# A change to a kernel

A Trainium2 kernel in raw Bass. Each change is traced through the code before it is run; then its result is given, and at the end why.

## The inputs

From the reference program:

~~~python
kernel_name = 'mk_adaln_ffn_d2_seqx_r4_0a4ad8'
~~~

The reference program's inputs, by name, type and shape:

~~~text
x: float32 [32, 64, 1024]
itok_B_0_15: int32 [32]
itok_B_2_6: int32 [32]
L0_cond_weights: float32 [16, 64, 64]
L0_ffn_W_base: float32 [1024, 1024]
L0_ffn_b_base: float32 [1024]
L0_ffn_enc0: float32 [32, 1024]
L0_ffn_enc1: float32 [8, 1024]
L0_ffn_coefs0: float32 [3, 1024, 32]
L0_ffn_coefs1: float32 [3, 1024, 8]
L0_ffn_mask0: bool [3, 1024, 32]
L0_ffn_mask1: bool [3, 1024, 8]
L1_cond_W_gate: float32 [2752, 1024]
L1_cond_W_up: float32 [2752, 1024]
L1_cond_W_down: float32 [1024, 2752]
L1_cond_A_gate: float32 [1, 16, 16, 1024]
L1_cond_B_gate: float32 [1, 16, 2752, 16]
L1_cond_A_up: float32 [1, 16, 16, 1024]
L1_cond_B_up: float32 [1, 16, 2752, 16]
L1_cond_A_down: float32 [1, 16, 16, 2752]
L1_cond_B_down: float32 [1, 16, 1024, 16]
L1_ffn_weight: float32 [1024, 1024]
L1_ffn_bias: float32 [1024]
~~~

## The kernel

This version passes the check below. Parts that the changes do not touch are left out, as marked.

~~~python
from contextlib import ExitStack
import concourse.bass as bass
from concourse import mybir
F32 = mybir.dt.float32
F32R = mybir.dt.float32r
U8 = mybir.dt.uint8
ALU = mybir.AluOpType
ACT = mybir.ActivationFunctionType
P = 128
H = 1024
KC = H // P
F = 2752
PT = 3
# ... lines 14 to 17 left out
G = 512
S = 64
NB = 32
NG = NB * S // G
# ... lines 22 to 25 left out
STACK = 3 * RL
# ... lines 27 to 31 left out
SPLIT_X, SPLIT_W, SPLIT_REM, SPLIT_GU, SPLIT_BD = 0, 4, 12, 13, 55
# ... lines 33 to 50 left out
START = 1
CONSTS = 4
S1_BANKS = ((0, 2), (2, 4), (4, 6))
OUT_BANKS = (0, 1, 2, 6, 7, 3, 4, 5)
X1_BANKS = {True: (6, 7, 0, 1, 0, 1, 2, 0), False: (6, 7, 0, 1, 2, 3, 0, 1)}
BESIDE = {0: ("B", 0), 1: ("B", 1), 2: ("B", 2), 3: ("AG", 0), 4: ("AU", 1), 5: ("REM", None), 6: ("G0", None)}
WEIGHT_BANKS = 2
# ... lines 58 to 66 left out
def build_layers(nc, x, cond_index, lora_index, cond_w, W_base, b_base, enc0, enc1, coefs, masks, fourier, scratch,
                 W_gate, W_up, W_down, A_gate, B_gate, A_up, B_up, A_down, B_down, sign_w, bias, identity,
                 own_batch, out):
    with ExitStack() as ctx:
        def sb(name, shape, dtype):
            return ctx.enter_context(nc.sbuf_tensor(name, shape, dtype))
        def sem(name):
            return ctx.enter_context(nc.semaphore(name))
        with ExitStack() as early:
            def early_sb(name, shape, dtype=F32):
                return early.enter_context(nc.sbuf_tensor(name, shape, dtype))[:]
# ... lines 78 to 88 left out
        with ExitStack() as late:
            late.enter_context(nc.sbuf_tensor("below_out", [P, 2 * KC * G + 7168], F32))
            out_sb = late.enter_context(nc.sbuf_tensor("out_sb", [P, G // 32, P], F32))
        x1 = sb("x1", [P, 2, KC, G], F32R)
        hidden = sb("hidden", [P, 9216], F32R)
# ... lines 94 to 100 stand in the diff
        split = sb("split", [P, SPLIT_SLOTS, 2, H], F32R)
        lora_b_rem = sb("lora_b_rem", [P, 3, 2, P], F32R)
        mix = sb("mix", [P, 2, 3, P], F32R)
        mixed = turned[:].rearrange("p (s k t) -> p s k t", s=2, k=KC)
        signs = turned[:].rearrange("p (m o) -> p m o", m=KC)
# ... lines 106 to 111 left out
        nat = sb("nat", [P, NAT_SLOTS, H], F32)
        nat_a = sb("nat_a", [P, 2, 4, 256], F32)
        nat_b = sb("nat_b", [P, 2, 4, 2, PT * RANK], F32)
        nat_b_rem = sb("nat_b_rem", [P, 2, 2, 2, RANK], F32)
        nat_ad = sb("nat_ad", [P, 4, 96], F32)
        nat_c = sb("nat_c", [P, 4, P], F32)
        acc = sb("acc", [P, 10, G], F32)
        gated = sb("gated", [P, G], F32)
        act_f = sb("act_f", [P, G], F32)
        own_sb = sb("own_sb", [P, GB + 4], F32)
        b_col = sb("b_col", [P, KC], F32)
        bias_col = sb("bias_col", [P, KC], F32)
        out_halves = [out_sb[:], nat_down[:].rearrange("p a b -> p (a b)")[:, 0:G // 32 * P]
                      .rearrange("p (n c) -> p n c", c=P)]
        ps = ctx.enter_context(nc.psum_tensor("ps", [P, 8, 512], F32))
        ident_in, const_in, const_set = sem("ident_in"), sem("const_in"), sem("const_set")
        coef_in, enc_in = sem("coef_in"), sem("enc_in")
        table_in = [sem(f"table_in{i}") for i in range(4)]
        base_in = [sem(f"base_in{i}") for i in range(BASE_SLOTS)]
        kept_step, wsum_done, g_psum, g_read = sem("kept_step"), sem("wsum_done"), sem("g_psum"), sem("g_read")
        base_turned, w_psum, w_added = sem("base_turned"), sem("w_psum"), sem("w_added")
        w_stored = [sem(f"w_stored{u}") for u in range(KC)]
        nat_full = [sem(f"nat_full{i}") for i in range(NAT_SLOTS)]
        nat_c_full = [sem(f"nat_c_full{p}") for p in range(4)]
        nat_down_full, nat_b_full = sem("nat_down_full"), sem("nat_b_full")
        nat_a_full = [sem("nat_a_full0"), sem("nat_a_full1")]
        nat_b_rem_full, nat_ad_full, nat_sign_full = sem("nat_b_rem_full"), sem("nat_ad_full"), sem("nat_sign_full")
        pool_passed = sem("pool_passed")
        plain_hi, plain_lo = sem("plain_hi"), sem("plain_lo")
        piece_turned, piece_hi, piece_lo = sem("piece_turned"), sem("piece_hi"), sem("piece_lo")
        mix_hi, mix_lo = sem("mix_hi"), sem("mix_lo")
        mixed_psum, mixed_hi, mixed_lo = sem("mixed_psum"), sem("mixed_hi"), sem("mixed_lo")
# ... lines 144 to 150 stand in the diff
        gate_psum, up_psum = sem("gate_psum"), sem("up_psum")
        gate_read, up_read = sem("gate_read"), sem("up_read")
# ... lines 153 to 158 stand in the diff
        block = ctx.enter_context(nc.Block())
        def nat_slot(g, n):
            return (NAT_UNITS * g + n) % NAT_SLOTS
        def nat_filled(g, q, n):
            return (PART_UNITS // NAT_SLOTS * q + (NAT_UNITS * g + n) // NAT_SLOTS + 1) * 128
        def is_last(q):
            return isinstance(q, int) and q == NQ - 1
        def piece_number(g, q, c):
# ... lines 167 to 172 stand in the diff
                for dst, src in ((b_col, b_base), (bias_col, bias)):
                    for hq in range(4):
                        with nc.allow_non_contiguous_dma(reason="1024 words, once"):
                            sp.dma_start(dst[32 * hq:32 * hq + 32, :], src.rearrange("(q k h) -> q h k", q=4, k=KC)[hq])\
                              .then_inc(const_in, 16)
            base_rows = W_base.rearrange("(oq u oo) (hq c) -> u hq oo oq c", oq=4, u=KC, hq=4)
            def load_base(u):
                if u >= BASE_SLOTS:
                    sp.wait_ge(base_turned, u - BASE_SLOTS + 1)
                for hq in range(4):
                    sp.dma_start(base[32 * hq:32 * hq + 32, u % BASE_SLOTS], base_rows[u, hq])\
                      .then_inc(base_in[u % BASE_SLOTS], 16)
            x_rows = x.rearrange("(n p) c -> n p c", p=P)
            part_rows = [a[0:FB, :].rearrange("(q fq ff j) (hq c) -> q ff fq j hq c", q=NQ, fq=4, j=PT, hq=4)
                         for a in (W_gate, W_up)]
            rest_rows = [a[FB:F, :].rearrange("(fq ff) (hq c) -> hq ff fq c", fq=2, hq=4) for a in (W_gate, W_up)]
            sign_rows = sign_w.rearrange("(b u o) (hq c) -> u hq o b c", u=KC, b=4, hq=4)
# ... lines 190 to 194 left out
            def free_nat(g, q, n):
                if n >= NAT_GU + 3:
                    name = ("nextG0", "nextU0", "nextG1", "U1", "G2", "U2")[n - NAT_GU - 3]
                    if n >= NAT_GU + 6:
                        sp.wait_ge(piece_turned, piece_number(g, q, first_of(name) + 2))
                    elif isinstance(q, int) and q == 0:
                        sp.wait_ge(piece_turned, piece_number(g, 0, first_of(name.removeprefix("next")) + 2))
                    else:
                        sp.wait_ge(piece_turned, piece_number(g, q - 1, first_of(name) + 2))
                elif n >= 3:
                    kind, what = before[n]
                    if kind == "plain":
                        sp.wait_ge(plain_lo, 12 * g + what + 1)
                    else:
                        sp.wait_ge(piece_turned, piece_number(g, 0, first_of(what) + 2))
            def nat_quadrant(g, hq, n):
                return nat[32 * hq:32 * hq + 32, nat_slot(g, n), :].rearrange("p (b c) -> p b c", b=4)
            def load_gate_up(g, q, n, part, k):
                free_nat(g, q, n)
                for hq in range(4):
                    src = part_rows[k % 2][bass.ds(part, 1), :, :, k // 2, hq, :].rearrange("a f b c -> (a f) b c")
                    sp.dma_start(nat_quadrant(g, hq, n), src).then_inc(nat_full[nat_slot(g, n)], 32)
            def load_down(part):
                for fq in range(4):
                    sp.dma_start(nat_down[32 * fq:32 * fq + 32],
                                 down_rows[bass.ds(part, 1), fq].rearrange("a h b c -> (a h) b c"))\
                      .then_inc(nat_down_full, 16)
            def load_sign_part(g, q):
                if not isinstance(q, int):
                    sp.wait_ge(piece_turned, piece_number(g, q - 1, first_of("Sq") + 2))
                elif q == 0:
                    sp.wait_ge(piece_turned, piece_number(g, 0, first_of("AU") + 2))
                else:
                    before_last = (NQ - 2, "Sq") if q == 6 else (NQ - 1, "S6")
                    sp.wait_ge(piece_turned, piece_number(g, before_last[0], first_of(before_last[1]) + 2))
                for hq in range(4):
# ... lines 231 to 237 stand in the diff
                    free_nat(g, 0, n)
                elif ahead is not None:
                    sp.wait_ge(piece_turned, piece_number(ahead, NQ - 1, first_of(("U1", "G2", "U2")[p]) + 2))
                sp.dma_start(nat[:, nat_slot(g, n), :], x_rows[4 * g + p]).then_inc(nat_full[nat_slot(g, n)], 128)
            def load_weight(g, u):
                n = NAT_W + u
# ... lines 244 to 255 stand in the diff
                    sp.dma_start(nat_down[32 * quadrant:32 * quadrant + 32, :, 0:32], down_rest[quadrant % 2])\
                      .then_inc(nat_down_full, 16)
            def load_part(g, q):
# ... lines 259 to 263 left out
                sp.wait_ge(piece_turned, piece_number(g, q, first_of("D2") + 2))
                load_down(q + 1)
                load_gate_up(g, q, NAT_GU + PART_UNITS + 2, q + 1, 2)
            def group(g):
                free_nat(g, 0, NAT_REM)
                for t in range(2):
                    for hq in range(4):
                        sp.dma_start(nat_quadrant(g, hq, NAT_REM)[:, 2 * t:2 * t + 2, :], rest_rows[t][hq])\
# ... lines 272 to 274 left out
                sp.wait_ge(out_stored[1], 64 * (START + g))
# ... lines 276 to 278 left out
                with sp.Fori(1, NQ - 1) as q:
# ... lines 280 to 285 left out
            sp.dma_start(act_f[:, 0:P], identity).then_inc(ident_in, 16)
            sp.dma_start(own_sb[:], own_batch).then_inc(ident_in, 16)
            for p in range(3):
                load_x(0, p)
            for i in range(2):
                sp.dma_start(coef[i], coefs[i].rearrange("e (p c) r -> p e (c r)", c=KC)).then_inc(coef_in, 16)
                sp.dma_start(coef_mask[i], masks[i].rearrange("e (p c) r -> p e (c r)", c=KC)).then_inc(coef_in, 16)
            load_x(0, 3)
            for n in range(3):
                sp.dma_start(enc[R0 * n:R0 * n + R0, :], enc0).then_inc(enc_in, 16)
                sp.dma_start(enc[3 * R0 + R1 * n:3 * R0 + R1 * n + R1, :], enc1).then_inc(enc_in, 16)
            table_rows = fourier.rearrange("(p c) n -> p c n", c=KC)
            for i in range(4):
                sp.dma_start(table[:, 2 * i:2 * i + 2], table_rows[:, 2 * i:2 * i + 2]).then_inc(table_in[i], 16)
            for u in range(BASE_SLOTS):
                load_base(u)
            for semaphore in out_stored:
                sp.sem_inc(semaphore, 64 * START)
# ... lines 304 to 306 left out
            sp.wait_ge(plain_lo, 4)
            for slot in range(NAT_SLOTS):
                sp.sem_inc(nat_full[slot], 128 * sum(nat_slot(0, n) == slot for n in range(NAT_W, NAT_W + KC)))
            for g in range(NG - 1):
# ... lines 311 to 313 left out
                load_x(g + 1, 3, g)
                load_weight(g + 1, 0)
                load_weight(g + 1, 1)
                store(g)
# ... lines 318 to 326 stand in the diff
                      for a in (B_gate, B_up)]
            b_rest = [a[0, :, FB:F, :].rearrange("a (fq ff) r -> a ff fq r", fq=2) for a in (B_gate, B_up)]
            ad_rows = A_down[0, :, :, 0:FB].rearrange("a r (q fq c) -> q a fq r c", q=NQ, fq=4)
            ad_last = A_down[0, :, :, FB:F].rearrange("a r (fq c) -> a fq r c", fq=2)
# ... lines 331 to 341 left out
            def load_a(index, a, slot):
                for b, i in enumerate(index):
                    pool.dma_start(nat_a[b % 2::2, slot, b // 2, :],
                                   a[0, bass.ds(i, 1)].rearrange("a r (hq c) -> hq (a r) c", hq=4))\
# ... lines 346 to 375 left out
            def group(g):
                index = chosen(lora_index, g)
                wait(piece_lo, START + LOW_PIECES * g)
                load_a(index, A_gate, 0)
                wait(piece_turned, PIECES * g)
                load_a(index, A_up, 1)
                load_b(index, 0)
# ... lines 383 to 389 stand in the diff
                load_ad(index, 0)
                with pool.Fori(0, NQ - 1) as q:
                    wait_turned(g, q - 1, "nextB", 3)
                    load_b(index, q + 1)
# ... lines 394 to 399 left out
            for g in range(NG - 1):
# ... lines 401 to 405 left out
            group(NG - 1)
        HALVES = ((slice(0, P // 2), slice(0, G // 2)), (slice(P // 2, P), slice(G // 2, G)))
        def rest_columns(kind):
            return lora_b_rem[:, kind].rearrange("p t (n f) -> p (t n) f", n=2)[:, 0::3, :]
        def rank_bank_pair(j):
            return ps[:, RANK_BANKS + j, 0:256].rearrange("p (s t) -> p s t", s=2)
        def rank_bank(row, word):
            return ps[row:row + 64, RANK_BANKS:RANK_BANKS + 4, P * word:P * word + P]
        def bank_of(c):
            return ps[:, T_BANK + c % 2, :]
        def down(s, m):
            return down_later[:, s, m - 1, :] if m else down_first[:, s, :]
# ... lines 418 to 422 left out
        def sign_target(u, half):
            return signs[:, 4 * half:4 * half + 4, bass.ds(P * u, P)]
        @block.scalar
        def _(act):
            def copy(dst, src):
                return act.activation(dst, src, ACT.Copy)
# ... lines 429 to 440 left out
            def plain_unit(g, i, n, m):
                act.wait_ge(nat_full[nat_slot(g, n)], nat_filled(g, 0, n))
                slot_read(g, 0, m)
                copy(*tiled(i, split[:, m % SPLIT_SLOTS, 0, :], nat[:, nat_slot(g, n), :])).then_inc(plain_hi, 1)
# ... lines 445 to 458 left out
            def sign_unit(g, q, name, u):
                c = first_of(name)
                for half in range(2):
                    piece(g, q, c + half, sign_target(u, half),
                          bank_of(c + half).rearrange("p (m o) -> p m o", m=4), ACT.Sign)
            def down_tile(g, q, j):
                c = first_of(f"D{j}")
                act.wait_ge(down_psum, START + DOWNS * g + STAGE * q)
                for half in range(2):
                    piece(g, q, c + half, down_w[:, 0, j, 4 * half:4 * half + 4, :],
                          bank_of(c + half).rearrange("p (m h) -> p m h", m=4))
            def lora_b_tiles(g, q, name, part, js=range(PT)):
                c = first_of(name)
                act.wait_ge(up_psum, START + TILES * g + PT * part)
                for j in js:
                    doubled(g, q, c + j, [lora_b[:, kind, j].rearrange("p t f -> p (t f)") for kind in range(2)],
                            bank_of(c + j)[:, 0:256])
            def cond(g, p):
                act.wait_ge(nat_c_full[p], 32 * (g + 1))
                act.wait_ge(mixed_psum, START + 8 * g + max(0, 2 * p - 2))
                copy(mix[:, p % 2, 0, :], nat_c[:, p, :]).then_inc(mix_hi, 1)
            def mixing(g, e):
                p, kh = e // 2, e % 2
                b0, b1 = S1_BANKS[e % 3]
                src = ps[:, b0:b1, :].rearrange("p a (k n t) -> p (a k) n t", k=2, n=2)
                act.wait_ge(mixed_psum, START + 8 * g + e + 1)
                copy(acc[:, 4 * kh:4 * kh + 4, P * p:P * p + P], src[:, :, 1, :]).then_inc(xt_copied, 1)
                copy(mixed[:, 0, 4 * kh:4 * kh + 4, P * p:P * p + P], src[:, :, 0, :]).then_inc(mixed_hi, 1)
            def x1_tile(g, u):
                act.wait_ge(x1_sum, 8 * g + u + 1)
                copy(x1[:, 0, u, :], acc[:, u, :]).then_inc(x1_hi, 1)
            def adapter_unit(g, name, n):
                c = first_of(name)
                for half in range(2):
                    piece(g, 0, c + half, pairs[:, 4 * half:4 * half + 4, :, n, :],
                          bank_of(c + half).rearrange("p (k j r) -> p k j r", k=4, j=4))
            def ranks(g):
                act.wait_ge(rank_psum, g + 1)
                act.wait_ge(out_sum, START + 8 * g)
# ... lines 498 to 504 stand in the diff
                        tokens = slice(P * j, P * j + P)
                        last = copy(lora_t[32 * j:32 * j + 32, n, :, tokens],
                                    act_f[32 * n:32 * n + 32, tokens].unsqueeze(1).to_broadcast([32, 2, P]))
                last.then_inc(rank_hi, 2)
            def down_ranks(g):
                act.wait_ge(ranks_added, g + 1)
                for (rows, tokens), (other, _) in zip(HALVES, HALVES[::-1]):
                    last = copy(gated[rows, tokens], act_f[other, tokens])
                last.then_inc(ranks_moved, 1)
                act.wait_ge(rank_sum, 3 * g + 3)
                for rows, tokens in HALVES:
                    last = copy(rest_in[rows, 0, tokens], act_f[rows, tokens])
                last.then_inc(rank_hi, 1)
            def act_rest(g):
                act.wait_ge(up_read, START + ACTS * g)
                act.wait_ge(rest_psum, g + 1)
                for (_, tokens), (other, _) in zip(HALVES, HALVES[::-1]):
                    last = act.activation(gated[other, tokens], ps[0:64, 2, tokens], ACT.Silu)
                last.then_inc(gate_read, 1)
                act.wait_ge(rank_lo, START + 3 * g + 2)
                copy(act_f[0:64, 256:512], ps[64:128, 2, 256:512]).then_inc(rest_moved, 1)
                act.wait_ge(up_read, START + ACTS * g + 1)
                for (_, tokens), (other, _) in zip(HALVES, HALVES[::-1]):
                    last = copy(rest_in[other, 0, tokens], act_f[other, tokens])
                last.then_inc(act_hi, 1)
            def act_tile(g, q, j):
                act.wait_ge(up_read, START + ACTS * g + PT * q + j + 1)
                act.wait_ge(gate_psum, TILES * g + PT * q + j + 1)
                act.activation(gated[:], ps[:, 2 * j % 3, :], ACT.Silu).then_inc(gate_read, 1)
                act.wait_ge(up_read, START + ACTS * g + PT * q + j + 2)
                copy(acts[:, 0, j, :], act_f[:]).then_inc(act_hi, 1)
            def last_weights(g, q, name, slot_of):
                c = first_of(name)
                for half in range(2):
                    cols = slice(512 * half, 512 * half + 512)
# ... lines 540 to 576 left out
            def made_unit(u):
                slot_read(0, 0, SPLIT_W + u)
                act.wait_ge(w_added, u + 1)
                copy(split[:, (SPLIT_W + u) % SPLIT_SLOTS, 0, :], base_t[:, u]).then_inc(plain_hi, 1)
# ... lines 581 to 593 left out
            def first_layer_all(g, making):
                act.wait_ge(out_psum, START + 8 * g)
                for u in range(KC):
# ... lines 597 to 607 left out
                    elif n is not None:
# ... lines 609 to 613 left out
                    elif name is not None:
# ... lines 615 to 620 left out
                doubled(g, 0, c, [rest_columns(kind) for kind in range(2)],
                        bank_of(c)[:, 0:P].rearrange("p (t f) -> p t f", t=2))
            def group(g, last):
                act.wait_ge(x1_psum, 8 * g + KC)
                act.wait_ge(out_stored[0], 64 * (START + g))
                ranks(g)
                unit(g, 0, "U0", SPLIT_GU + 1)
                unit(g, 0, "G1", SPLIT_GU + 2)
# ... lines 629 to 635 stand in the diff
                    part(g, q, False)
                part(g, NQ - 1, True)
                down_ranks(g)
                sign_unit(g, NQ - 1, "S7", 7)
                for m in range(KC):
                    if m == 1:
                        act.wait_ge(down_psum, START + DOWNS * (g + 1))
                    act.wait_ge(down_added, ADDED + DOWNS * (g + 1) - KC + m + 1)
                    copy(down(0, m), acc[:, m, :]).then_inc(down_hi, 1)
                if not last:
# ... lines 646 to 651 stand in the diff
            mixing_all(0, False)
            for u in range(3):
                made_unit(u)
                store_weight(u)
            store_weight(3)
            first_layer_all(0, True)
            for g in range(NG - 1):
                group(g, False)
            group(NG - 1, True)
        @block.vector
        def _(dve):
            def lo(dst, full, hi):
                return dve.tensor_tensor(dst, full, hi.bitcast(F32), ALU.subtract)
            def plain_unit(g, i, n, m):
                s = m % SPLIT_SLOTS
                dve.wait_ge(plain_hi, 12 * g + i + 1)
                lo(*tiled(i, split[:, s, 1, :], nat[:, nat_slot(g, n), :], split[:, s, 0, :])).then_inc(plain_lo, 1)
# ... lines 669 to 675 left out
            def piece_low(g, q, c, dst, src, hi):
                dve.wait_ge(piece_hi, piece_number(g, q, c) + 1)
                lo(dst, src, hi).then_inc(piece_lo, 1)
            def doubled_low(g, q, c, kinds, src):
                dve.wait_ge(piece_hi, piece_number(g, q, c) + 1)
                for kind, (rows, _) in enumerate(HALVES):
                    last = lo(kinds[2][rows], src[rows], kinds[kind][rows])
                last.then_inc(piece_lo, 1)
            def turn_unit(g, q, c, rows):
                for half in range(2):
                    turn(g, q, c + half, bank_of(c + half).rearrange("p (k b h) -> p k b h", k=4, b=4),
# ... lines 687 to 716 left out
            def b_down_unit(g, q):
                dve.wait_ge(nat_a_full[0], 128 * (2 * g + 2))
                c = first_of("BD")
                rows = nat_a[:, 0].rearrange("p a c -> p (a c)").rearrange("p (q m s r) -> p m q r s", q=4, m=KC, s=2)
                for half in range(2):
# ... lines 722 to 724 left out
                    for m4 in range(4):
                        for hq in range(4):
                            t = dve.transpose(bank_of(c + half)[:, P * m4 + 32 * hq:P * m4 + 32 * hq + 32],
                                              rows[:, 4 * half + m4, hq])
# ... lines 729 to 733 left out
            def down_tile(g, q, j):
                c = first_of(f"D{j}")
                dve.wait_ge(nat_down_full, 64 * (8 * g + q + 1))
                rows = nat_down[:].rearrange("p (q m) (f j) -> p m q f j", q=4, j=PT)
                for half in range(2):
                    turn(g, q, c + half, bank_of(c + half).rearrange("p (m q h) -> p m q h", m=4, q=4),
                         rows[:, 4 * half:4 * half + 4, :, :, j])
                for half in range(2):
                    ms = slice(4 * half, 4 * half + 4)
                    piece_low(g, q, c + half, down_w[:, 1, j, ms, :], bank_of(c + half).rearrange("p (m h) -> p m h", m=4),
                              down_w[:, 0, j, ms, :])
            def down_rest(g, q):
                c = first_of("DREM")
                dve.wait_ge(nat_down_full, 64 * (8 * g + 8))
                rows = nat_down[:, :, 0:32].rearrange("p (q m) f -> p m q f", q=4)
                for half in range(2):
                    turn(g, q, c + half, bank_of(c + half).rearrange("p (m q h) -> p m q h", m=4, q=4),
                         rows[:, 4 * half:4 * half + 4])
            def a_down_rest(g):
                c = first_of("ADREM")
                dve.wait_ge(nat_ad_full, 128 * (9 * g + 2))
# ... lines 755 to 761 stand in the diff
                dve.wait_ge(nat_ad_full, 128 * (9 * g + q + 3))
                turn(g, q, c, bank_of(c)[:, 0:PT * P].rearrange("p (j b a) -> p j b a", j=PT, b=4),
                     nat_ad[:].rearrange("p b (f j) -> p j b f", j=PT))
                piece_low(g, q, c, lora_ad[:, :, 1:3, :],
                          bank_of(c)[:, 0:PT * P].rearrange("p (j h r) -> p j h r", j=PT, h=2), lora_ad[:, :, 0::3, :])
            def lora_b_turn(g, q, name, j):
                c = first_of(name) + j
                rows = nat_b[:].rearrange("p t fq s (j r) -> p j (t fq) r s", j=PT)
                turn(g, q, c, bank_of(c)[:, 0:256].rearrange("p (n r s) -> p n r s", n=8, r=RANK), rows[:, j])
            def lora_b_low(g, q, name, j):
                c = first_of(name) + j
                doubled_low(g, q, c, [lora_b[:, kind, j].rearrange("p t f -> p (t f)") for kind in range(3)],
                            bank_of(c)[:, 0:256])
# ... lines 775 to 781 left out
            def lora_b_rest(g):
                c = first_of("BREM")
                dve.wait_ge(nat_b_rem_full, 256 * (g + 1))
                turn(g, 0, c, bank_of(c)[:, 0:P].rearrange("p (n r s) -> p n r s", n=4, r=RANK),
                     nat_b_rem[:].rearrange("p t fq s r -> p (t fq) r s"))
                doubled_low(g, 0, c, [rest_columns(kind) for kind in range(3)],
                            bank_of(c)[:, 0:P].rearrange("p (t f) -> p t f", t=2))
            def cond(g, p):
                dve.wait_ge(mix_hi, 4 * g + p + 1)
                lo(mix[:, p % 2, 2, :], nat_c[:, p, :], mix[:, p % 2, 0, :]).then_inc(mix_lo, 1)
            def mixing(g, e):
                p, kh = e // 2, e % 2
                b0, b1 = S1_BANKS[e % 3]
                src = ps[:, b0:b1, :].rearrange("p a (k n t) -> p (a k) n t", k=2, n=2)[:, :, 0, :]
                at = (slice(4 * kh, 4 * kh + 4), slice(P * p, P * p + P))
                dve.wait_ge(mixed_hi, 8 * g + e + 1)
                lo(mixed[:, 1, at[0], at[1]], src, mixed[:, 0, at[0], at[1]]).then_inc(mixed_lo, 1)
            def x1_total(g, u):
                dve.wait_ge(x1_psum, 8 * g + u + 1)
                dve.wait_ge(xt_copied, 8 * g + 8)
                dve.scalar_tensor_tensor(out=acc[:, u, :], in0=ps[:, X1_BANKS[g == 0][u], :], scalar=b_col[:, u:u + 1],
                                         in1=acc[:, u, :], op0=ALU.add, op1=ALU.add).then_inc(x1_sum, 1)
            def x1_low(g, u):
                dve.wait_ge(x1_hi, 8 * g + u + 1)
                lo(x1[:, 1, u, :], acc[:, u, :], x1[:, 0, u, :]).then_inc(x1_lo, 1)
            def ranks(g):
                whole, moved = (v[0:64, :].rearrange("p (j t) -> p j t", j=4) for v in (act_f, gated))
# ... lines 809 to 811 left out
                dve.tensor_tensor(whole, rank_bank(0, 1), moved, ALU.add).then_inc(rank_step, 1)
                dve.wait_ge(rank_step, 2 * g + 1)
                dve.tensor_tensor(whole, rank_bank(0, 0), whole, ALU.add).then_inc(rank_step, 1)
                dve.wait_ge(rank_step, 2 * g + 2)
                halves = act_f[0:64, :].rearrange("p (j h s) -> p j h s", j=4, h=2)
# ... lines 817 to 823 stand in the diff
                        to, tokens = 32 * ((j + 2) % 4), slice(P * j, P * j + P)
                        last = lo(lora_t[to:to + 32, n, 1, tokens], act_f[rows, tokens], rank_hi_words[rows, tokens])
                last.then_inc(rank_lo, 2)
            def down_columns(g):
                dve.wait_ge(down_added, ADDED + DOWNS * (g + 1) - KC)
                dve.wait_ge(act_lo, START + ACTS * (g + 1))
                dve.tensor_tensor(act_f[:].rearrange("p (h t) -> p h t", h=2), acc[:, KC:, 0:256], acc[:, KC:, 256:512],
                                  ALU.add).then_inc(ranks_added, 1)
            def down_ranks(g):
                dve.wait_ge(ranks_moved, g + 1)
                for rows, tokens in HALVES:
                    last = dve.tensor_tensor(act_f[rows, tokens], act_f[rows, tokens], gated[rows, tokens], ALU.add)
                last.then_inc(ranks_whole, 1)
                dve.wait_ge(ranks_whole, g + 1)
                for i, (rows, tokens) in enumerate(HALVES):
                    t = act_f[rows, tokens].rearrange("p (b s) -> p b s", b=4)
                    last = dve.tensor_tensor(t, t, own_sb[rows, 4 * i:4 * i + 4].unsqueeze(2).to_broadcast([64, 4, S]),
# ... lines 841 to 843 left out
                for rows, tokens in HALVES:
                    last = lo(rest_in[rows, 1, tokens], act_f[rows, tokens], rest_in[rows, 0, tokens])
                last.then_inc(rank_lo, 1)
            def act_rest(g):
                dve.wait_ge(gate_read, ACTS * g + 1)
                dve.wait_ge(rest_moved, g + 1)
                dve.tensor_tensor(act_f[64:128, 0:256], ps[64:128, 2, 0:256], gated[64:128, 0:256], ALU.mult)
                dve.tensor_tensor(act_f[0:64, 256:512], gated[0:64, 256:512], act_f[0:64, 256:512], ALU.mult)\
                   .then_inc(up_read, 1)
                dve.wait_ge(act_hi, ACTS * g + 1)
                for (_, tokens), (other, _) in zip(HALVES, HALVES[::-1]):
                    last = lo(rest_in[other, 1, tokens], act_f[other, tokens], rest_in[other, 0, tokens])
                last.then_inc(act_lo, 1)
            def act_tile(g, q, j):
# ... lines 858 to 861 left out
                dve.tensor_tensor(act_f[:], ps[:, (2 * j + 1) % 3, :], gated[:], ALU.mult).then_inc(up_read, 1)
                dve.wait_ge(act_hi, n + 1)
                lo(acts[:, 1, j, :], act_f[:], acts[:, 0, j, :]).then_inc(act_lo, 1)
            def down_first(g, i):
# ... lines 866 to 868 left out
                dve.tensor_copy(acc[:, i, :], ps[:, DOWN_BANKS[i], :]).then_inc(down_added, 1)
            def down_add(g, q, i):
# ... lines 871 to 873 left out
                dve.tensor_tensor(acc[:, i, :], ps[:, DOWN_BANKS[i], :], acc[:, i, :], ALU.add).then_inc(down_added, 1)
# ... lines 875 to 880 left out
            def down_low(g, m):
                dve.wait_ge(down_hi, 8 * g + m + 1)
                lo(down(1, m), acc[:, m, :], down(0, m)).then_inc(down_lo, 1)
            def part(g, q, last, add=down_add):
# ... lines 885 to 913 left out
                for i in range(3):
                    add(g, q, i)
                weight_unit(g, q, "nextU0", NAT_GU + 7, SPLIT_GU + 7)
                for i in range(3, 5):
                    add(g, q, i)
                weight_unit(g, q, "nextG1", NAT_GU + 8, SPLIT_GU + 8)
                for i in range(5, STAGE):
                    add(g, q, i)
            def out_tile(g, o, dst):
                dve.wait_ge(out_psum, START + 8 * g + o + 1)
                dve.wait_ge(out_sum, START + 8 * g + o)
                dve.scalar_tensor_tensor(out=gated[:], in0=ps[:, OUT_BANKS[o], :], scalar=bias_col[:, o:o + 1],
                                         in1=x1[:, 0, o, :].bitcast(F32), op0=ALU.add, op1=ALU.add).then_inc(out_read, 1)
                dve.wait_ge(out_read, START + 8 * g + o + 1)
                dve.wait_ge(out_turned, START + 8 * g + o)
# ... lines 929 to 934 stand in the diff
                    if p < 2:
                        cond(g, p)
            def first_weight_unit(g, u):
                plain_unit(g, 4 + u, NAT_W + u, SPLIT_W + u)
            def made_unit(u):
                s = (SPLIT_W + u) % SPLIT_SLOTS
                dve.wait_ge(plain_hi, 4 + u + 1)
                lo(split[:, s, 1, :], base_t[:, u], split[:, s, 0, :]).then_inc(plain_lo, 1)
            def mixing_all(g, weights, beside=None):
                for e in range(8):
                    if beside is not None:
# ... lines 946 to 954 left out
            def adapter_sum():
# ... lines 956 to 958 left out
                for i in range(2):
                    dve.wait_ge(kept_step, i + 1)
                    dve.tensor_tensor(coef[i][:, 0], kept[i][:, 0], kept[i][:, 1], ALU.add).then_inc(kept_step, 1)
                for i in range(2):
                    dve.wait_ge(kept_step, i + 3)
                    dve.tensor_tensor(coef[i][:, 1], coef[i][:, 0], kept[i][:, 2], ALU.add).then_inc(kept_step, 1)
# ... lines 965 to 974 left out
            def add_weight(u):
# ... lines 976 to 979 left out
                dve.tensor_tensor(tile, made[:, :, u % 2, :], tile, ALU.add).then_inc(w_added, 1)
            def stacked(dst, src, column, done):
# ... lines 982 to 985 left out
                for to, full in parts:
                    last = dve.scalar_tensor_tensor(out=to, in0=to.bitcast(F32), scalar=low, in1=full, op0=ALU.mult,
                                                    op1=ALU.add)
                last.then_inc(g_read, 1)
            def low_rank_rows(e):
# ... lines 991 to 1001 left out
                dve.tensor_copy(near, ps[0:STACK, 6, :]).then_inc(g_read, 1)
                dve.wait_ge(g_read, 3)
                dve.tensor_tensor(far, near, ps[0:STACK, 7, :], ALU.subtract).then_inc(g_read, 1)
                dve.wait_ge(g_read, 4)
                dve.tensor_tensor(near, ps[0:STACK, 7, :], near, ALU.add).then_inc(g_read, 1)
# ... lines 1007 to 1036 left out
            def beside_turn(g, u):
# ... lines 1038 to 1042 left out
                elif n is not None:
                    adapter_turn(g, name, n)
                elif name is not None:
                    weight_turn(g, 0, name, {"REM": NAT_REM, "G0": NAT_GU}[name])
            def beside_lows(g, u):
# ... lines 1048 to 1050 left out
                elif n is not None:
                    adapter_lows(g, name, n)
                elif name is not None:
                    unit_lows(g, 0, first_of(name), {"REM": SPLIT_REM, "G0": SPLIT_GU}[name])
            def group(g, last):
# ... lines 1056 to 1060 left out
                dve.wait_ge(out_stored[0], 64 * (START + g))
                part(g, 0, False, lambda g, q, i: down_first(g, i))
                with dve.Fori(1, NQ - 1) as q:
                    part(g, q, False)
                part(g, NQ - 1, True)
                for m in range(1, KC):
# ... lines 1067 to 1078 stand in the diff
            dve.memset(nat_c[:], 0.0).then_inc(const_set, 1)
            dve.memset(lora_b_rem[:].bitcast(F32), 0.0).then_inc(const_set, 1)
            dve.wait_ge(ident_in, 32)
            for s in range(2):
                dve.tensor_copy(mix[:, s, 1, :], act_f[:, 0:P]).then_inc(const_set, 1)
            dve.wait_ge(const_set, CONSTS)
            for semaphore in (piece_lo, mix_lo, up_read, out_read, out_sum, out_turned, rank_lo, act_lo):
# ... lines 1086 to 1092 left out
            for g in range(NG - 1):
                group(g, False)
            group(NG - 1, True)
        @block.tensor
        def _(pe):
# ... lines 1098 to 1103 left out
            def mixing(g, e, before):
# ... lines 1105 to 1108 left out
                if e < 3:
                    if before is not None:
# ... lines 1111 to 1114 left out
                for k in range(4):
# ... lines 1116 to 1121 left out
                    mm = pe.matmul(dst, xs[1], both, start=False, stop=True)
                mm.then_inc(mixed_psum, 1)
            def first_layer(g, u, half=None):
# ... lines 1125 to 1135 left out
                for k in range(KC):
# ... lines 1137 to 1139 left out
                    mm = product(ps[:, X1_BANKS[g == 0][u], t], stationary(m, k), [mixed[:, s, k, t] for s in range(2)],
                                 k == 0, k == KC - 1)
                if half != 0:
                    mm.then_inc(x1_psum, 1)
# ... lines 1144 to 1149 left out
            def of_x1(dst, m, last, wait=lambda k: None):
                for k in range(KC):
                    wait(k)
                    mm = product(dst, stationary(m, k), [x1[:, s, k, :] for s in range(2)], k == 0, last and k == KC - 1)
                return mm
            def ranks(g):
                wait_unit(g, 0, "AU")
                pe.wait_ge(x1_sum, 8 * g + 7)
                for k in range(KC):
                    pe.wait_ge(x1_lo, 8 * g + k + 1)
                    for j in range(4):
                        mm = pe.matmul(rank_bank_pair(j), pairs[:, k, j].rearrange("p w r -> p (w r)"),
                                       x1[:, :, k, P * j:P * j + P], start=(k == 0), stop=(k == KC - 1))
                mm.then_inc(rank_psum, 1)
            def gate_up_rest(g):
                wait_unit(g, 0, "REM")
                pe.wait_ge(rank_sum, 3 * g + 2)
                of_x1(ps[:, 2, :], SPLIT_REM, False).then_inc(rest_read, 1)
            def gate_up_rest_adapter(g):
# ... lines 1169 to 1171 left out
                for t in range(2):
                    mm = adapter_product(ps[:, 2, :], [lora_b_rem[:, kind, t, :] for kind in range(3)], t, t == 1)
                mm.then_inc(rest_psum, 1)
            def gate_up_weight(g, q, k, name, in_part, first=False):
# ... lines 1176 to 1179 left out
                elif j == 0:
# ... lines 1181 to 1184 left out
                of_x1(ps[:, k % 3, :], SPLIT_GU + k, False)
            def gate_up_adapter(g, q, k, first=False):
# ... lines 1187 to 1190 left out
                adapter_product(ps[:, k % 3, :], [lora_b[:, kind, j, t, :] for kind in range(3)], t, True)\
# ... lines 1192 to 1198 left out
            def down_part(g, q, last):
# ... lines 1200 to 1202 left out
                def ranks(half, js, stop):
                    tokens = HALVES[half][1]
                    for j in js:
                        mm = pe.matmul(ps[:, rank_banks[half], :].rearrange("p (s t) -> p s t", s=2),
                                       lora_ad[:, j, 2 * half:2 * half + 2, :].rearrange("p b r -> p (b r)"),
# ... lines 1208 to 1216 stand in the diff
                    for j in js:
                        mm = product(ps[:, banks[i], :], [down_w[:, s, j, m, :] for s in range(2)],
                                     [acts[:, s, j, :] for s in range(2)], j == 0, stop and j == PT - 1)
                    return mm
                def last_products(i):
                    for half, (_, tokens) in enumerate(HALVES):
                        mm = product(ps[:, banks[i], tokens], stationary(SPLIT_BD + half, i - 2),
                                     [rest_in[:, s, tokens] for s in range(2)], False, half == 1)
                    mm.then_inc(down_psum, 1)
# ... lines 1226 to 1268 left out
            def sign_product(g, o, m):
                for s in range(2):
                    mm = pe.matmul(ps[:, OUT_BANKS[o], :], signs[:, m, P * o:P * o + P], down(s, m),
                                   start=(m == 0 and s == 0), stop=(m == KC - 1 and s == 1))
                if m == KC - 1:
                    mm.then_inc(out_psum, 1)
# ... lines 1275 to 1284 left out
            def weight_pair(v):
# ... lines 1286 to 1291 left out
                for k in range(KC):
                    mm = pe.matmul(ps[:, WEIGHT_BANKS + k // 2, 256 * (k % 2):256 * (k % 2) + 256], enc_s[:, k],
                                   low_v[:, 2 * v:2 * v + 2], start=True, stop=True)
                mm.then_inc(w_psum, 1)
            def low_rank_product():
                pe.wait_ge(wsum_done, 2)
                for c in range(KC):
# ... lines 1299 to 1301 left out
                    mm = pe.matmul(ps[0:STACK, 6 + odd, :], wsum[:, c], table[:, c], start=(c < 2), stop=(c >= 6))
                mm.then_inc(g_psum, 1)
# ... lines 1304 to 1316 left out
            def group(g, last):
# ... lines 1318 to 1329 left out
                down_part(g, NQ - 1, True)
                pe.wait_ge(up_read, START + ACTS * (g + 1))
                pe.wait_ge(piece_hi, PIECES * (g + 1))
                for m in range(KC):
# ... lines 1334 to 1342 stand in the diff
            pe.wait_ge(const_set, CONSTS)
            for semaphore in (down_psum, mixed_psum, up_psum, out_psum):
                pe.sem_inc(semaphore, START)
            mixing_all(0, making=True)
            weight_pair(0)
            first_layer_all(0, True)
            for g in range(NG - 1):
                group(g, False)
            group(NG - 1, True)
# ... lines 1352 to 1355 left out
def shape_constants():
# ... lines 1357 to 1369 left out
    copy = np.where(row < 3 * R0, row // R0, (row - 3 * R0) // R1)
    pair = 0.5 * (row[:, None] % 2 == np.arange(2)[None, :])
    low = -(copy[:, None] == np.array([2, 1])[None, :]).astype(float)
# ... lines 1373 to 1398 left out
~~~

## The check

Each version is built for the chip and then run in the instruction-level simulator with its race detector on. The run must end, and the outputs must be finite and agree with the reference within bounds. A version can fail by a data race, a semaphore race, a deadlock, NaN or inf, wrong values, a read of memory that it has not written, or a refusal by the build. The simulator fills memory that was never written with NaN and refuses most reads of bytes that still belong to an earlier tile.

## Change 1, to the kernel above

~~~diff
--- before.py
+++ after.py
@@ -94,7 +94,7 @@
         lora_b = sb("lora_b", [P, 3, PT, 2, P], F32R)
         lora_t = sb("lora_t", [P, 2, 2, G], F32R)
         lora_ad = sb("lora_ad", [P, PT, 4, 64], F32R)
-        ad_rest = sb("ad_rest", [P, 2, 64], F32R)
+        ad_rest = sb("ad_rest", [P, 2, 2, 64], F32R)
         rest_in = sb("rest_in", [P, 2, G], F32R)
         nat_down = sb("nat_down", [P, 32, 96], F32)
         turned = sb("turned", [P, 2 * KC * G], F32R)
@@ -144,7 +144,7 @@
         xt_copied = sem("xt_copied")
         x1_psum, x1_sum, x1_hi, x1_lo = sem("x1_psum"), sem("x1_sum"), sem("x1_hi"), sem("x1_lo")
         rank_psum, rank_moved, rank_step = sem("rank_psum"), sem("rank_moved"), sem("rank_step")
-        rank_words, lora_t_zeroed = sem("rank_words"), sem("lora_t_zeroed")
+        rank_words, ranks_zeroed = sem("rank_words"), sem("ranks_zeroed")
         rank_sum, rank_hi, rank_lo = sem("rank_sum"), sem("rank_hi"), sem("rank_lo")
         ranks_added, ranks_moved, ranks_whole = sem("ranks_added"), sem("ranks_moved"), sem("ranks_whole")
         rest_read, rest_psum, rest_moved = sem("rest_read"), sem("rest_psum"), sem("rest_moved")
@@ -153,6 +153,7 @@
         act_hi, act_lo = sem("act_hi"), sem("act_lo")
         down_psum, down_added = sem("down_psum"), sem("down_added")
         down_hi, down_lo = sem("down_hi"), sem("down_lo")
+        x1_biased, last_half = sem("x1_biased"), sem("last_half")
         out_psum, out_read = sem("out_psum"), sem("out_read")
         out_sum, out_turned = sem("out_sum"), sem("out_turned")
         out_stored = [sem("out_stored0"), sem("out_stored1")]
@@ -167,6 +168,10 @@
             return PIECES * g + PART_PIECES * q + c
         def low_number(g, q, c):
             return LOW_PIECES * g + PART_LOWS * q + lows_before(c, LAST if is_last(q) else PART)
+        out_rows = out.rearrange("(g n t) (hq a c) -> g hq a t n c", g=NG, t=32, hq=4, a=2)
+        def last_store(n, hq):
+            tokens = slice(8 * n, 8 * n + 8)
+            return out_rows[NG - 1, hq, 1][:, tokens, :], out_halves[1][32 * hq:32 * hq + 32, tokens, :]
         @block.sync
         def _(sp):
             def constants():
@@ -231,7 +236,6 @@
                     sp.dma_start(nat_a[32 * hq:32 * hq + 32, 1],
                                  sign_rows[bass.ds(q, 1), hq].rearrange("a o b c -> (a o) b c"))\
                       .then_inc(nat_sign_full, 16)
-            out_rows = out.rearrange("(g n t) (hq a c) -> g hq a t n c", g=NG, t=32, hq=4, a=2)
             def load_x(g, p, ahead=None):
                 n = NAT_X + p
                 if p == 3:
@@ -244,12 +248,17 @@
                 free_nat(g, 0, n)
                 sp.wait_ge(w_stored[u], 16)
                 sp.dma_start(nat[:, nat_slot(g, n), :], scratch[u]).then_inc(nat_full[nat_slot(g, n)], 128)
-            def store(g):
-                for half in range(2):
+            def store(g, halves=range(2)):
+                for half in halves:
                     sp.wait_ge(out_turned, START + 8 * g + 4 * half + 4)
                     for hq in range(4):
                         sp.dma_start(out_rows[bass.ds(g, 1), hq, half].rearrange("a t n c -> (a t) n c"),
                                      out_halves[half][32 * hq:32 * hq + 32]).then_inc(out_stored[half], 16)
+            def store_last():
+                for n in range(2):
+                    sp.wait_ge(out_turned, START + 8 * NG + n)
+                    for hq in range(2):
+                        sp.dma_start(*last_store(n, hq)).then_inc(out_stored[1], 16)
             def load_down_rest(g):
                 sp.wait_ge(piece_turned, piece_number(g, NQ - 1, first_of("D2") + 2))
                 for quadrant in range(4):
@@ -318,9 +327,10 @@
                 for u in range(2, KC):
                     load_weight(g + 1, u)
             group(NG - 1)
-            store(NG - 1)
+            store(NG - 1, range(1))
+            store_last()
             for s in range(2):
-                sp.wait_ge(out_stored[s], 64 * (START + NG))
+                sp.wait_ge(out_stored[s], 64 * (START + NG + s))
         @block.gpsimd
         def _(pool):
             b_rows = [a[0, :, 0:FB, :].rearrange("a (q fq ff j) r -> q a ff fq (j r)", q=NQ, fq=4, j=PT)
@@ -383,7 +393,9 @@
                 load_rest(index)
                 if g == 0:
                     wait(w_added, KC)
-                    pool.memset(lora_t[:].bitcast(F32), 0.0).then_inc(lora_t_zeroed, 1)
+                    pool.memset(rest_in[:].bitcast(F32), 0.0).then_inc(ranks_zeroed, 1)
+                    pool.memset(ad_rest[:].bitcast(F32), 0.0).then_inc(ranks_zeroed, 1)
+                    pool.memset(lora_t[:].bitcast(F32), 0.0).then_inc(ranks_zeroed, 1)
                 wait_turned(g, 0, "AG", 2)
                 load_b_down(index)
                 wait_turned(g, 0, "ADREM", 1)
@@ -498,7 +510,7 @@
                 copy(gated[0:64, :].rearrange("p (j t) -> p j t", j=4), rank_bank(64, 0)).then_inc(rank_moved, 1)
                 act.wait_ge(rank_sum, 3 * g + 2)
                 copy(rank_hi_words, act_f[0:64, :]).then_inc(rank_words, 1)
-                act.wait_ge(lora_t_zeroed, 1)
+                act.wait_ge(ranks_zeroed, 3)
                 act.wait_ge(up_psum, START + TILES * g)
                 for n in range(2):
                     for j in range(4):
@@ -629,7 +641,7 @@
                 c = first_of("ADREM")
                 act.wait_ge(piece_turned, piece_number(g, 0, c) + 1)
                 for i, ((_, _), (other, _)) in enumerate(zip(HALVES, HALVES[::-1])):
-                    wrote = copy(ad_rest[other, i, :], bank_of(c)[other, 64 * i:64 * i + 64])
+                    wrote = copy(ad_rest[other, i, i, :], bank_of(c)[other, 64 * i:64 * i + 64])
                 wrote.then_inc(piece_hi, 1)
                 act_rest(g)
                 with act.Fori(0, NQ - 1) as q:
@@ -646,6 +658,11 @@
                     mixing_ahead(g + 1)
                     mixing_all(g + 1, True)
                     first_layer_all(g + 1, False)
+                    return
+                for n in range(2):
+                    act.wait_ge(out_turned, START + 8 * NG + n)
+                    for hq in range(2, 4):
+                        act.dma_start(*last_store(n, hq)).then_inc(out_stored[1], 16)
             act.wait_ge(const_set, 2)
             act.activation(gated[:, 0:1], lora_b_rem[:, 0, 0, 0:1].bitcast(F32), ACT.Silu)
             mixing_ahead(0)
@@ -755,7 +772,7 @@
                 turn(g, 0, c, bank_of(c)[:, 0:P].rearrange("p (b a) -> p b a", b=4), nat_ad[:, :, 0:32])
                 dve.wait_ge(piece_hi, piece_number(g, 0, c) + 1)
                 for i, ((_, _), (other, _)) in enumerate(zip(HALVES, HALVES[::-1])):
-                    last = lo(ad_rest[other, 1 - i, :], bank_of(c)[other, 64 * i:64 * i + 64], ad_rest[other, i, :])
+                    last = lo(ad_rest[other, i, 1 - i, :], bank_of(c)[other, 64 * i:64 * i + 64], ad_rest[other, i, i, :])
                 last.then_inc(piece_lo, 1)
             def a_down_tiles(g, q):
                 c = first_of("AD")
@@ -817,7 +834,7 @@
                 own = own_sb[0:64, GB + 2:GB + 4].unsqueeze(1).unsqueeze(3).to_broadcast([64, 4, 2, S])
                 dve.tensor_tensor(halves, halves, own, ALU.mult).then_inc(rank_sum, 2)
                 dve.wait_ge(rank_words, g + 1)
-                dve.wait_ge(lora_t_zeroed, 1)
+                dve.wait_ge(ranks_zeroed, 3)
                 for n in range(2):
                     rows = slice(32 * n, 32 * n + 32)
                     for j in range(4):
@@ -929,6 +946,24 @@
                 dve.tensor_tensor(act_f[:], gated[:], x1[:, 1, o, :].bitcast(F32), ALU.add).then_inc(out_sum, 1)
                 dve.wait_ge(out_sum, START + 8 * g + o + 1)
                 dve.transpose(dst, act_f[:].rearrange("p (n t) -> p n t", t=32)).then_inc(out_turned, 1)
+            def biased(o):
+                dve.wait_ge(down_lo, 8 * (NG - 1) + o + 1)
+                dve.scalar_tensor_tensor(out=acc[:, o, :], in0=x1[:, 0, o, :].bitcast(F32), scalar=bias_col[:, o:o + 1],
+                                         in1=x1[:, 1, o, :].bitcast(F32), op0=ALU.add, op1=ALU.add).then_inc(x1_biased, 1)
+            def last_out_tile(o, half=None):
+                n = START + 8 * (NG - 1) + o
+                if half == 0:
+                    dve.wait_ge(last_half, 1)
+                else:
+                    dve.wait_ge(out_psum, n + 1)
+                dve.wait_ge(x1_biased, o + 1)
+                dve.wait_ge(out_turned, n + (half or 0))
+                t = slice(0, G) if half is None else slice(256 * half, 256 * half + 256)
+                dve.tensor_tensor(act_f[:, t], ps[:, OUT_BANKS[0 if half else o], t], acc[:, o, t], ALU.add).then_inc(out_sum, 1)
+                dve.wait_ge(out_sum, n + 1 + (half or 0))
+                c = slice(32 * (o % 4), 32 * (o % 4) + 32)
+                dve.transpose(out_halves[o // 4][:, t.start // 32:t.stop // 32, c],
+                              act_f[:, t].rearrange("p (n t) -> p n t", t=32)).then_inc(out_turned, 1)
             def mixing_ahead(g):
                 for p in range(3):
                     plain_unit(g, p, NAT_X + p, SPLIT_X + p)
@@ -1067,12 +1102,21 @@
                     down_low(g, m)
                 if not last:
                     mixing_ahead(g + 1)
+                if last:
+                    for o in range(8):
+                        biased(o)
                 for half in range(2):
                     dve.wait_ge(out_stored[half], 64 * (START + g))
                     if half:
                         dve.wait_ge(piece_turned, piece_number(g, NQ - 1, first_of("DREM") + 2))
                     for o in range(4 * half, 4 * half + 4):
-                        out_tile(g, o, out_halves[half][:, :, 32 * (o % 4):32 * (o % 4) + 32])
+                        if not last:
+                            out_tile(g, o, out_halves[half][:, :, 32 * (o % 4):32 * (o % 4) + 32])
+                        elif o < 7:
+                            last_out_tile(o)
+                        else:
+                            for tokens in range(2):
+                                last_out_tile(o, tokens)
                 if not last:
                     mixing_all(g + 1, True)
                     first_layer_all(g + 1, False)
@@ -1208,9 +1252,8 @@
                                        acts[:, :, j, tokens], start=(j == 0), stop=(stop and j == PT - 1))
                     return mm
                 def ranks_rest(half):
-                    rows, tokens = HALVES[1 - half][0], HALVES[half][1]
                     return pe.matmul(ps[:, rank_banks[half], :].rearrange("p (s t) -> p s t", s=2),
-                                     ad_rest[rows].rearrange("p b r -> p (b r)"), rest_in[rows, :, tokens],
+                                     ad_rest[:, half].rearrange("p b r -> p (b r)"), rest_in[:, :, HALVES[half][1]],
                                      start=False, stop=True)
                 def tiles(i, js, stop=True):
                     m = i - 2 if last else i
@@ -1334,9 +1377,19 @@
                     pe.wait_ge(down_lo, 8 * g + m + 1)
                     for o in range(4):
                         sign_product(g, o, m)
-                for o in range(4, 8):
+                for o in range(4, 7 if last else 8):
                     for m in range(KC):
                         sign_product(g, o, m)
+                if last:
+                    for half in range(2):
+                        tokens = slice(256 * half, 256 * half + 256)
+                        if half:
+                            pe.wait_ge(out_sum, START + 8 * g + 1)
+                        for m in range(KC):
+                            for s in range(2):
+                                mm = pe.matmul(ps[:, OUT_BANKS[(7, 0)[half]], tokens], signs[:, m, 7 * P:], down(s, m)[:, tokens],
+                                               start=(m == 0 and s == 0), stop=(m == KC - 1 and s == 1))
+                        mm.then_inc((last_half, out_psum)[half], 1)
                 if not last:
                     mixing_all(g + 1, g)
                     first_layer_all(g + 1, False)
~~~

### Trace

1. The diff, hunk by hunk.
   - `ad_rest` grows from [P, 2, 64] to [P, 2, 2, 64]: 512 bytes more per partition.
   - `lora_t_zeroed` becomes `ranks_zeroed`; `x1_biased` and `last_half` are new semaphores.
   - `out_rows` moves above the engine blocks; `last_store` is new.
   - SP: `store` takes `halves`, `store_last` is new, and the closing wait rises for `out_stored[1]`.
   - Pool: memsets of `rest_in` and `ad_rest` before that of `lora_t`.
   - Act and DVE `ranks`: wait for 3 instead of 1.
   - Act and DVE ADREM: writes to `ad_rest[other, i, i]` and `ad_rest[other, i, 1 - i]`.
   - Act, last group: four output DMAs.
   - DVE: `biased`, `last_out_tile`, and a changed output loop for the last group.
   - PE: `ranks_rest` contracts 128 partitions; output tile 7 of the last group is split over banks 5 and 0.

2. Contents of `ad_rest`. HALVES[0] has rows 0..63, tokens 0..255; HALVES[1] the others. At i=0, `other` is rows 64..127: hi goes to [64:128, 0, 0], lo to [64:128, 0, 1]. At i=1: hi to [0:64, 1, 1], lo to [0:64, 1, 0]. The old `ranks_rest(0)` read rows 64..127 as (hi, lo), and half 1 read rows 0..63 as (lo, hi). The new `ad_rest[:, half]` flattens to the same 128 columns, plus 64 extra rows that must be zero. Only the memset writes those rows, so the added products vanish if the moving values are finite.

3. Are the extra rows of `rest_in` finite? `ranks_rest(0)` also reads rows 0..63, tokens 0..255. In group 0 these are memset zeros. In later groups they hold what `down_ranks` wrote with `rest_in[rows, 0, tokens]` and its lo twin: finite rank values. Weight zero times finite is zero.

4. Does `down_ranks` overwrite those rows while PE reads them? Act's write waits `rank_sum` 3g+3, which follows DVE's `ranks_added`; `down_columns` waits `down_added` past the rank tiles `acc[:, KC:]`, which were read from the banks that `ranks_rest` fills. The write follows the read.

5. Do the memsets precede first real writes? Pool increments `ranks_zeroed` three times and both consumers wait for 3, the total, so no subset of Pool completions can satisfy it. Act calls `ranks(g)` first in `group`, before ADREM and `act_rest`; DVE's lo writes follow `piece_hi`/`act_hi` from Act. PE's operands arrive after those writers, so the zeroing is ordered transitively.

6. Do the memsets hit early-stage bytes still in use? From `x1` up, word offsets are: x1 0..8192, hidden to 17408, lora_b to 19712, lora_t to 21760, lora_ad to 22528, ad_rest to 22784, rest_in to 23808, nat_down to 26880, then `turned`. After `wait(w_added, KC)`, the shown early tensor still read is `base_t` (by `made_unit` and the weight stores): 8 × 1024 = 8192 words. It cannot reach `turned`, since `mixed` lives there during mixing, before the made weights are used. A `base_t` ending beyond 22528 and by 26880 starts between 14336 and 18688, and so covers `lora_t`, which the passing version memsets after the same wait. The early declarations are left out, but on the printed sizes the new memsets add no exposure.

7. Space: 512 bytes of growth; SPLIT_SLOTS and NAT_SLOTS are left out, so no total can be formed.

8. `biased(o)` overwrites `acc[:, o]`. Its readers are Act's copy into `down(0, o)` and DVE's `down_low`. The wait `down_lo >= 8*(NG-1)+o+1` follows `down_low`, which itself waited `down_hi`. Both reads are over. It computes (x1 hi + bias) + x1 lo into SBUF; then `last_out_tile` adds PSUM: the same sum as `out_tile` in another order.

9. PE and DVE counts in the last group, NG=4, base B = START+24.
   - o=0..6 take `out_psum` to B+7; half 0 gives `last_half` 1; half 1 gives `out_psum` B+8.
   - DVE o=0: waits `out_psum` B+1, `x1_biased` 1, `out_turned` B; `out_sum` becomes B+1, then the transpose makes `out_turned` B+1.
   - DVE o=3: waits `out_psum` B+4 and `out_turned` B+3; ends at B+4.
   - DVE o=7 half 0: waits `last_half` 1, `out_turned` B+7; `out_sum` B+8, `out_turned` B+8.
   - Half 1: waits `out_psum` B+8, `out_turned` B+8; `out_sum` B+9, `out_turned` B+9.
   The `act_f` rewrite always follows the previous transpose, and each transpose waits for its own sum.

10. Does the second use of bank 0 collide? PE waits `out_sum >= START+8g+1`, which is DVE's completed read of bank 0 for o=0. The Trainium skill's PSUM page says a first matmul clears bits across the whole bank; bank 0's earlier sum is already consumed. DVE then reads bank 5 (half 0) while PE writes bank 0: different banks. DVE's index `OUT_BANKS[0 if half else o]` gives 5 for half 0, 0 for half 1, and o for None. Both sides agree.

11. Shapes: `signs[:, m, 7*P:]` is [P, 128], the moving operand [P, 256], output [P, 256]. The transpose takes [P, 8, 32] to `out_halves[1][:, 0:8 or 8:16, 96:128]`.

12. Could PE and DVE block each other? PE needs only DVE's o=0 before half 1; o=0 needs `out_psum` B+1, issued earlier, and `biased`, which needs only earlier `down_lo`. No cycle. `out_read` is no longer raised in the last group; its printed later uses belong to no further group.

13. Stores. `last_store(n, hq)` pairs [32, 8, 128] with [32, 8, 128]. n=0 waits `out_turned` START+32 = B+8: o=4..6 and half 0 are done, and half 1 writes tokens blocks 8..15, disjoint. n=1 waits B+9. SP does hq 0,1, Act hq 2,3, so all four quadrants are stored once.

14. `out_stored[1]`: 64·START + 64·3 before, plus 8 DMAs × 16 = 128, giving 64·(START+5). The final wait is 64·(START+NG+1) = the same total. The DMA page of the Trainium skill says only the full increment shows the data landed; nothing waits on a partial value with both queues in flight. `out_stored[0]` ends at 64·(START+4), as waited. DMAs from Act are a legal issuing path.

15. `out_halves[1]` lies in `nat_down`; DVE keeps the wait on DREM + 2 and on `out_stored[1]` before o=4, so neither the old weights nor group 2's store is overwritten.

16. Weighing: every count closes and each new access has an ordering line. The riskiest is half 1 of tile 7 into bank 0, closed by `pe.wait_ge(out_sum, START + 8 * g + 1)`. What remains open is the left-out early layout and the space total. The forecast is that the version passes.

Verdict before the run: it passes the check (chance of passing: 87 in 100).

### Result

The version passed the check. It also gave the right result on a Trainium2 chip.

## Why change 1 passed

A near version failed with a data race:

~~~text
PsumBankConflict: PSUM bank conflict (core 0): DVE READ(ps) and the earlier PE WRITE(ps) both use PSUM bank 5, partitions 0-31, and nothing orders them: the earlier instruction is PE instruction #9080 and engine DVE is only synchronized with PE instructions through #9064.
Prior Instruction I-15466 :  PE Matmult out=[dt.float32@ps_set+2816:[[4096, 128], [1, 256]]] in=[dt.float32r@hidden_set+6912:[[9216, 128], [1, 256]], dt.float32r@turned_set+8064:[[8192, 128], [1, 128]]] start_tensor_calc=False stop_tensor_calc=True tile_size=(128, 128) tile_position=(0, 0)  update:S[out_psum]++1
[cut]
~~~

From that version to this one:

~~~diff
--- before.py
+++ after.py
@@ -960,5 +960,5 @@
                 dve.wait_ge(out_turned, n + (half or 0))
                 t = slice(0, G) if half is None else slice(256 * half, 256 * half + 256)
-                dve.tensor_tensor(act_f[:, t], ps[:, OUT_BANKS[o], t], acc[:, o, t], ALU.add).then_inc(out_sum, 1)
+                dve.tensor_tensor(act_f[:, t], ps[:, OUT_BANKS[0 if half else o], t], acc[:, o, t], ALU.add).then_inc(out_sum, 1)
                 dve.wait_ge(out_sum, n + 1 + (half or 0))
                 c = slice(32 * (o % 4), 32 * (o % 4) + 32)
@@ -1384,7 +1384,9 @@
                     for half in range(2):
                         tokens = slice(256 * half, 256 * half + 256)
+                        if half:
+                            pe.wait_ge(out_sum, START + 8 * g + 1)
                         for m in range(KC):
                             for s in range(2):
-                                mm = pe.matmul(ps[:, OUT_BANKS[7], tokens], signs[:, m, 7 * P:], down(s, m)[:, tokens],
+                                mm = pe.matmul(ps[:, OUT_BANKS[(7, 0)[half]], tokens], signs[:, m, 7 * P:], down(s, m)[:, tokens],
                                                start=(m == 0 and s == 0), stop=(m == KC - 1 and s == 1))
                         mm.then_inc((last_half, out_psum)[half], 1)
~~~

The easiest place to break was output tile 7 of the last group, split so that DVE adds its first half while PE still multiplies the second.

In the near version both halves went to `OUT_BANKS[7]`, bank 5. PE's second half did not wait for DVE's read of the first, and of PE's semaphores DVE's half 0 waits only for `last_half` 1, which PE raises before the second half. The message shows this: PE instruction #9080 writes at ps offset 2816, which is bank 5 (5 × 512 = 2560) plus column 256, and DVE is synchronized with PE only through #9064. The second half is 8 × 2 = 16 matmuls, so #9064 is the last matmul of the first half, the one that raises `last_half`. The read is therefore the half-0 `tensor_tensor` of `last_out_tile`, columns 0 to 255. Disjoint columns do not help: the PSUM page's rule is guarding by bank × quadrant, not by address.

In this version `OUT_BANKS[(7, 0)[half]]` sends half 1 to bank 0, and DVE follows with `OUT_BANKS[0 if half else o]`. Bank 0 still held tile 0, so `pe.wait_ge(out_sum, START + 8 * g + 1)` holds PE until DVE's first add of that group has read it. DVE's half-1 read of bank 0 waits for `out_psum` START + 32, raised by PE's last matmul. PE's half 1 and DVE's half 0 therefore touch different banks.

The trace in hindsight. Step 10 decided it: it separated the halves into banks 5 and 0 and closed the reuse of bank 0 with the `out_sum` wait, and step 9's counts recount correctly. Step 6 rests on the left-out early declarations and partly on the passing version's memset of `lora_t`, and step 7 could form no space total. The result settles both for this build: the memsets of `rest_in` and `ad_rest` drew no complaint, and the extra 512 bytes fitted. Right values came out on the chip as well, which the simulator alone would not have shown.

To carry over. When one output tile is split so that a reader takes the first half while PE computes the second, check that the halves lie in different PSUM banks, and that PE waits for the earlier read of any bank it reuses.
